# A change to a kernel

A Trainium2 kernel in raw Bass. Each change is traced through the code before it is run; then its result is given, and at the end why.

## The inputs

The reference program's inputs, by name, type and shape:

~~~text
x: float32 [1, 256, 512]
ctx_512: float32 [1, 4096, 128]
L0_xattn_Wq: float32 [2048, 512]
L0_xattn_w_kc_q: float32 [16, 128, 384]
L0_xattn_w_kc_kv: float32 [16, 128, 128]
L0_xattn_W_qr: float32 [16, 384, 64]
L0_xattn_W_kr: float32 [16, 128, 64]
L0_xattn_Wo: float32 [512, 2048]
L0_attn_ln_w: float32 [512]
L0_attn_ln_b: float32 [512]
L0_attn_W_in: float32 [512, 1536]
L0_attn_W_out: float32 [512, 512]
L0_ffn_w1: float32 [1408, 512]
L0_ffn_w2: float32 [512, 1408]
L0_ffn_w3: float32 [1408, 512]
~~~

## The kernel

This version passes the check below. Parts that the changes do not touch are left out, as marked.

~~~python
import concourse.bass as bass
from concourse import mybir
from contextlib import ExitStack
TOK = 256
TT = TOK // 128
DM = 512
DK = DM // 128
KEYS = 4096
DC = 128
XH = 16
HK = 128
DCQ = 384
QC = DCQ // 128
RR = 64
AH = 16
DH = DM // AH
# ... lines 17 to 23 left out
def program(nc, x_in, ctxT, kcos, ksin, qcos, qsin, wq, wkcq, wqr, wkr, wkv, wo,
            ln_w, ln_b, w_q, w_k, w_v, w_out, acos, asin, w1, w2, w3, out):
    f32, f32r, bf16, f16 = mybir.dt.float32, mybir.dt.float32r, mybir.dt.bfloat16, mybir.dt.float16
    ALU, ACT, AX = mybir.AluOpType, mybir.ActivationFunctionType, mybir.AxisListType
    KB = 1024
    EXLAG, LOLAG, AVLAG, CXLAG = 8, 16, 24, 32
    TURN, LAST = 48, 6
    KSCALE, QSCALE, PSCALE = 2.0 ** 15, 2.0 ** 15, 2.0 ** 15
    TINY = 1e-30
    NCH = KEYS // 512
    SPLIT_STEPS = (12, 14, 16, 17, 18, 19, 20, 21, 22, 23)
    PRODUCT_STEPS = (18, 19, 20, 21, 22, 23)
    EARLY = NCH
    STEPS = XH + 6
    QKV_BANK = ((4, 2, 3), (5, 6, 3))
# ... lines 39 to 41 left out
    with ctx:
        A = 16512
        B = A + 64 * KB
        C = B + 32 * KB
        D = C + 32 * KB
        EF = D + 32 * KB
        G = EF + 28 * KB
        def at(name, offset, shape, dt=f32):
            return nc.alloc_sbuf_tensor_at(name, shape, dt, offset=offset)
        WQG = 4
        wkcq_sb = at("wkcq_sb", A, [128, 2, WQG, DCQ])
# ... lines 53 to 68 stand in the diff
        KH = at("KH", B + 16 * KB, [128, KEYS], f16)
        KL = at("KL", B + 24 * KB, [128, KEYS], f16)
        split = at("split", C, [128, 4, 16, 2, 128], f16)
        QF = at("QF", D, [128, XH, TOK])
        pT16 = at("pT16", EF, [128, 4, 8, 2, 128], f16)
        wkv_sb = at("wkv_sb", EF + 16 * KB, [128, XH, HK])
# ... lines 75 to 78 left out
        wo_sb = [at(f"wo_sb{k}", o, [128, XH // 2, DM]) for k, o in enumerate((B, D + 16 * KB))]
        wo_lo = [at(f"wo_lo{k}", o, [128, XH // 2, DM], f32r) for k, o in enumerate((B, D + 16 * KB))]
        wo_hi = at("wo_hi", A, [128, XH, DM], f32r)
        winq_sb = at("winq_sb", C, [128, DK, DM])
        wink_sb = at("wink_sb", C + 8 * KB, [128, DK, DM])
        winv_sb = at("winv_sb", EF, [128, DK, DM])
        wout_sb = at("wout_sb", D, [128, FG, DM])
        h1 = at("h1", A + 54 * KB, [128, TT, DM])
        z1 = at("z1", A + 58 * KB, [128, TT, DM])
# ... lines 88 to 107 left out
        def small(name, shape, dt=f32):
            size = 4 if dt == f32 or dt == f32r else 2
            for n in shape[1:]:
                size *= n
            t = at(name, off[0], shape, dt)
            off[0] += (size + 31) // 32 * 32
            return t
# ... lines 115 to 118 left out
        qcur = at("qcur", shared, [128, 3, 2, TOK], f16)
# ... lines 120 to 127 left out
        qcos_sb = at("qcos_sb", tables, [128, QC * TOK])
        qsin_sb = at("qsin_sb", tables + 3 * KB, [128, QC * TOK])
# ... lines 130 to 137 left out
        nt = small("nt", [128, TT])
        mx = small("mx", [128, 3, 4])
        negm = small("negm", [128, 3])
# ... lines 141 to 149 stand in the diff
        qpart, qtotal, qunscale, qrec, qfac = [at(name, EF + 24 * KB + 64 * k, [128, XH]) for k, name in enumerate(
            ("qpart", "qtotal", "qunscale", "qrec", "qfac"))]
        qback = small("qback", [128, 3])
# ... lines 153 to 170 left out
        ps = ctx.enter_context(nc.psum_tensor("ps", [128, 8 * 512], f32))
        def bank(n, a=0, b=512):
            return ps[:, n * 512 + a:n * 512 + b]
        def sem(name):
            return ctx.enter_context(nc.semaphore(name))
# ... lines 176 to 193 left out
        dve_chain = sem("dve_chain")
# ... lines 195 to 211 left out
        kh_done = sem("kh_done")
        kl_done = sem("kl_done")
        kmul_done = sem("kmul_done")
        kr_done = sem("kr_done")
# ... lines 216 to 222 stand in the diff
        qtotal_done = sem("qtotal_done")
        qtotal_ps = sem("qtotal_ps")
# ... lines 225 to 234 stand in the diff
        qf_done = sem("qf_done")
        qhk_copied = sem("qhk_copied")
        qhk_done = sem("qhk_done")
# ... lines 238 to 240 left out
        qr_copied = sem("qr_copied")
        qr_done = sem("qr_done")
        qrope_done = sem("qrope_done")
# ... lines 244 to 259 left out
        wclip_done = sem("wclip_done")
        win_in = sem("win_in")
        wkv_in = sem("wkv_in")
# ... lines 263 to 269 stand in the diff
        wo_lo_done = sem("wo_lo_done")
        wout_in = sem("wout_in")
        wround_done = sem("wround_done")
# ... lines 273 to 284 left out
        ctx_in = [sem(f"ctx_in{k}") for k in range(2)]
        wo_in = [sem(f"wo_in{k}") for k in range(4)]
# ... lines 287 to 289 left out
        wqr_in = [sem(f"wqr_in{k}") for k in range(2)]
        wq_in = [sem(f"wq_in{k}") for k in range(XH // WQG)]
        def wait(eng, sem, value):
            if not isinstance(value, int) or value > 0:
                eng.wait_ge(sem, value)
        def attention_loop(eng, step, start, end):
# ... lines 296 to 299 left out
            with eng.Fori(2, LAST) as i:
                for s in range(TURN):
# ... lines 302 to 304 left out
        def global_step(i, s):
            return TURN * (i - 1) + 16 + s
# ... lines 307 to 313 left out
            return w[:, 2 * q // WQG % 2, :, first:first + 2 * HK]
        def score_bank(s):
            r, c = s // 8, s % 8 // 2
# ... lines 317 to 322 stand in the diff
            return w[h // (XH // 2)][:, h % (XH // 2), :]
        def k_rows(copy, t, a):
            part = slice(a * DH, (a + 1) * DH)
            return copy(kbd[part, a::HPG, t * 128:(t + 1) * 128], bank(t)[part, :].rearrange("p (g k) -> p g k", g=FG))
        block = ctx.enter_context(nc.Block())
        @block.sync
        def _(sp):
            def load_wq(g):
                if g >= 2:
                    sp.wait_ge(qhk_done, 2 * (g - 1))
# ... lines 333 to 336 left out
                sp.dma_start(wkcq_sb[:, g % 2], wkcq[:, g * WQG:(g + 1) * WQG, :]).then_inc(wkcq_in[g], 16)
            def load_ctx(n):
                if n >= 2:
# ... lines 340 to 371 stand in the diff
            load_wq(3)
            load_ctx(3)
            load_wkcq(3)
            for n in range(4, NCH):
                load_ctx(n)
            sp.wait_ge(qr_done, XH)
            sp.wait_ge(kl_done, NCH)
            for k in range(4):
                key = slice(k * 1024, (k + 1) * 1024)
# ... lines 381 to 391 stand in the diff
            sp.dma_start(acs[:, :, 1], asin).then_inc(lnp_in, 16)
            def turn_row(r):
                for c in range(4):
# ... lines 395 to 397 left out
                    part = split[:, split_slot(r, c // 2), c % 2 * 8:c % 2 * 8 + 8]
                    sp.dma_start_transpose(pT16[:, c].rearrange("p b x q -> p (b x) q"),
# ... lines 400 to 405 stand in the diff
            sp.dma_start(winv_sb[:, :, :], w_v).then_inc(win_in, 16)
            sp.dma_start(w1_sb[:, :], w1).then_inc(w1_in, 16)
# ... lines 408 to 416 left out
        def _(pool):
# ... lines 418 to 420 left out
            for m in (ident, identb):
                nc.gpsimd.affine_select(out=m[:, :], in_=m[:, :], compare_op=ALU.not_equal, fill=1.0, base=0,
# ... lines 423 to 434 stand in the diff
                    query_sum(p - 2)
# ... lines 436 to 444 stand in the diff
                if p != 3:
                    query_sum(p - 2)
            def head_queries(h):
                k = (h + 2) % 3
                pool.wait_ge(qfac_done, 1 if h < 2 else 2)
                wait(pool, scores_done, 8 * (h - 2))
                nc.gpsimd.tensor_scalar(qscaled[:, :], QF[:, h, :], qfac[:, h:h + 1], None, ALU.mult).then_inc(qscaled_done, 1)
                nc.gpsimd.tensor_copy(qback[:, k:k + 1], qunscale[:, h:h + 1]).then_inc(qcur_done, 1)
                pool.wait_ge(qscaled_done, h)
                nc.gpsimd.tensor_copy(qcur[:, k, 0], qscaled[:, :]).then_inc(qcur_done, 1)
                pool.wait_ge(qcur_done, 3 * h - 1)
                nc.gpsimd.tensor_tensor(qcur[:, k, 1], qscaled[:, :], qcur[:, k, 0], ALU.subtract).then_inc(qcur_done, 1)
                pool.wait_ge(qcur_done, 3 * h)
            def context_row(row):
                pool.wait_ge(acc_copied, row + 1)
                nc.gpsimd.tensor_tensor(ctx_rows[:, row, :], acc[:, row % 2, 0], acc[:, row % 2, 1], ALU.add)\
                    .then_inc(ctxc_done, 1)
            pool.wait_ge(qhk_done, XH // 2)
# ... lines 463 to 496 left out
        def _(pe):
            def transposes(dst, src, n, idn=ident):
                for c in range(n):
                    last = nc.tensor.transpose(dst[:, c * 128:(c + 1) * 128], src[:, c * 128:(c + 1) * 128], idn[:, :])
                return last
            def token_transposes(src, first, count):
                for t in range(TT):
                    for c in range(DK):
                        o = ps[:, first * 512 + c * TOK + t * 128:first * 512 + c * TOK + t * 128 + 128]
                        last = nc.tensor.transpose(o, src[:, t, c * 128:(c + 1) * 128], ident[:, :])
                last.then_inc(count, 1)
# ... lines 508 to 510 left out
                                     start=True, stop=True)
            pe.wait_ge(const_done, 4)
# ... lines 513 to 519 stand in the diff
                for a in range(2):
                    last = nc.tensor.matmul(bank(n % 2, a * TOK, (a + 1) * TOK), wkv_sb[:, 2 * n + a, :],
                                            ctx_c[:, 2 * n + a, :], start=True, stop=True)
                last.then_inc(ctxl_ps, 1)
            def output_product(t, h):
# ... lines 525 to 527 left out
                tok = slice(t * 128, (t + 1) * 128)
                nc.tensor.matmul(bank(2 + t), ctxl_hi[:, h, tok], wo_hi[:, h, :], start=(h == 0), stop=False)
                nc.tensor.matmul(bank(2 + t), ctxl_hi[:, h, tok], wo_part(wo_lo, h), start=False, stop=False)
                last = nc.tensor.matmul(bank(2 + t), ctxl_lo[:, h, tok], wo_hi[:, h, :], start=False, stop=(h == XH - 1))
                if h == XH - 1:
                    last.then_inc(xo_done, 1)
            def attention_step(i, s):
                if active(i, s, 0):
# ... lines 536 to 538 left out
                    if j == 0 and r % 2 == 0:
                        if first_row:
                            pe.wait_ge(qcur_first, 3)
                        else:
                            pe.wait_ge(qcur_done, 3 * (3 * i + r // 2 - 2))
                    if first_row:
                        pe.wait_ge(kh_done, j + 1)
                        pe.wait_ge(kl_done, j + 1)
                        if j == 0:
                            pe.wait_ge(qhk_copied, XH // 2)
                            pe.wait_ge(qfac_done, 1)
# ... lines 550 to 553 left out
                    if j % 2 == 0:
                        wait(pe, row_copied, 4 * row + j // 2 - 2)
                    o = bank(score_bank(s) + j % 2)
                    q = [qcur[:, r // 2, x, r % 2 * 128:r % 2 * 128 + 128] for x in range(2)]
                    key = slice(j * 512, (j + 1) * 512)
                    nc.tensor.matmul(o, q[0], KH[:, key], start=True, stop=False)
                    nc.tensor.matmul(o, q[0], KL[:, key], start=False, stop=False)
                    last = nc.tensor.matmul(o, q[1], KH[:, key], start=False, stop=True)
                    if j % 2 == 1:
                        last.then_inc(scores_done, 1)
                if active(i, s, AVLAG):
                    row, r = row_of(i, s, AVLAG)
                    b = (s - AVLAG) % 8
# ... lines 567 to 573 stand in the diff
                        pe.wait_ge(pt_in[b // 2], 16 * row + 16)
                    for k in range(4):
# ... lines 576 to 578 left out
                        last = nc.tensor.matmul(bank(6 + r % 2, 0, 128), VL[:, 4 * b + k, :], p[:, 0, :],
                                                start=False, stop=(b == 7 and k == 3))
                    last.then_inc(av_done, 1)
# ... lines 582 to 584 left out
                    output_product(0, PRODUCT_STEPS.index(s))
            def query_total(k):
# ... lines 587 to 593 stand in the diff
            token_transposes(z0, 0, zT_done)
            for p in range(STEPS):
                if p % 2 == 0 and p < XH:
                    q = p // 2
                    wait(pe, qhk_copied, q)
# ... lines 599 to 601 left out
                    for a in range(2):
                        head = slice(a * HK, (a + 1) * HK)
                        for c in range(DK):
# ... lines 605 to 610 left out
                            last = nc.tensor.matmul(o, lo, hT_hi[:, c, :], start=False, stop=(c == DK - 1))
                    last.then_inc(qhk_done, 1)
                h = p - 2
                if 0 <= h < XH:
# ... lines 615 to 617 left out
                    wait(pe, qrot_done, 5 * (h - 1))
                    for c in range(QC):
                        o = (2 + h % 2 * 2) * 512 + c * TOK
# ... lines 621 to 659 stand in the diff
                    if t == 0 and h == XH // 2:
                        value_product(XH // 2 - 1)
# ... lines 662 to 667 left out
            def project(t, j, chunks=range(DK)):
                w = (wink_sb, winq_sb, winv_sb)[j]
                pe.wait_ge(win_in, 48)
                for c in chunks:
                    if j == 0:
                        pe.wait_ge(hTn_done, t * DK + c + 1)
                    last = nc.tensor.matmul(bank(QKV_BANK[t][j]), hTn[:, c, t * 128:(t + 1) * 128], w[:, c, :],
                                            start=(c == 0), stop=(c == DK - 1))
                if c == DK - 1:
                    last.then_inc(qkv_done, 1)
# ... lines 678 to 697 left out
            def head_scores(u):
# ... lines 699 to 706 left out
                for a in range(2):
                    if u == 0:
                        pe.wait_ge(kbd_done[a], 2 * TT)
                    last = nc.tensor.matmul(bank(4 + u % 2 * 2 + a), qT[:, t, g, :],
# ... lines 711 to 770 left out
            def hidden_transposes(t):
                for k, (a, b) in enumerate(HPARTS):
                    pe.wait_ge(hb_done, 2 * t + k + 1)
                    wait(pe, hT_done, 2 * (t - 1) + k + 1)
                    for c in range(a // 128, b // 128):
                        o = bank(6 + k).bitcast(bf16)[:, c * 128 - a:(c + 1) * 128 - a]
                        last = nc.tensor.transpose(o, hb[:, t, c * 128:(c + 1) * 128], identb[:, :])
# ... lines 778 to 780 left out
            for t in range(TT):
                pe.wait_ge(h2T_done, t + 1)
                for j, w in enumerate((w1b, w3b)):
# ... lines 784 to 787 left out
                    for n in range(3):
                        a, b = n * 512, min((n + 1) * 512, FF)
                        for c in range(DK):
                            last = nc.tensor.matmul(bank(3 * j + n, 0, b - a), h2T[:, t, c * 128:(c + 1) * 128],
# ... lines 792 to 800 left out
            for t in range(TT):
# ... lines 802 to 807 left out
                for k, (a, b) in enumerate(HPARTS):
                    pe.wait_ge(hT_done, 2 * t + k + 1)
                    for c in range(a // 128, b // 128):
                        last = nc.tensor.matmul(bank(t), hT[:, t, c * 128:(c + 1) * 128], w2b[:, c * DM:(c + 1) * DM],
                                                start=(c == 0), stop=(c == FC - 1))
                last.then_inc(down_done, 1)
        @block.scalar
        def _(act):
# ... lines 816 to 821 left out
            def query_weight_high(q):
                act.wait_ge(wq_in[2 * q // WQG], 16)
                wait(act, qhk_done, q - 1)
                nc.scalar.activation(wq_hi[q % 2][:, :, :], wq_pair(wq_sb, q), ACT.Copy).then_inc(wq_hi_done, 1)
# ... lines 826 to 828 left out
            for b in range(2):
                nc.scalar.activation(hT_hi[:, 2 * b:2 * b + 2, :].rearrange("p c t -> p (c t)"), bank(b), ACT.Copy)\
                    .then_inc(hT_hi_done, 1)
            for p in range(STEPS):
                if p % 2 == 1 and p + 3 < XH:
                    query_weight_high((p + 3) // 2)
                if p % 2 == 0 and p < XH:
# ... lines 836 to 874 stand in the diff
            def accumulator_copy(row, par):
                act.wait_ge(av_done, 8 * row + 8)
                wait(act, ctxc_done, row - 1)
                nc.scalar.activation(acc[:, par].rearrange("p x q -> p (x q)"), bank(6 + par, 0, 256), ACT.Identity,
                                     scale=unscale[:, 0:1]).then_inc(acc_copied, 1)
            def attention_step(i, s):
                if s % 8 in (0, 1) and active(i, s, EXLAG):
                    row, r = row_of(i, s, EXLAG)
                    k, half = r % 3, s % 8
                    if half == 0:
                        act.wait_ge(negm_done, row + 1)
                    part = rows[:, k, half * 2048:(half + 1) * 2048]
                    nc.scalar.activation(part, part, ACT.Exp, bias=negm[:, k:k + 1],
                                         accum_out=zpart[:, k, half:half + 1]).then_inc(exp_done, 1)
                if s % 8 == 2 and active(i, s, CXLAG):
                    row, r = row_of(i, s, CXLAG)
                    accumulator_copy(row, r % 2)
                if s % 8 in (3, 4) and active(i, s, EXLAG):
                    row, r = row_of(i, s, EXLAG)
                    k, half = r % 3, s % 8 - 3
                    if half == 0:
                        act.wait_ge(rz_done, row + 1)
                    if isinstance(i, int) and row == 0:
                        act.wait_ge(qr_done, XH)
                    for c in range(2 * half, 2 * half + 2):
                        wait(act, pt_in[c], 16 * (row - 1))
                    nc.scalar.activation(split[:, split_slot(r, half), :, 0, :], rows[:, k, half * 2048:(half + 1) * 2048].rearrange(
                        "p (b k) -> p b k", k=128), ACT.Identity, scale=rz[:, k:k + 1]).then_inc(hi_done, 1)
                if last_turn(i) and s % 2 == 1 and 3 <= s < XH + 1:
                    context_high(s // 2 - 1)
                if last_turn(i) and s in SPLIT_STEPS:
                    output_weight_high(SPLIT_STEPS.index(s))
# ... lines 907 to 918 left out
            def abs_sum(j, c):
# ... lines 920 to 924 left out
                nc.scalar.activation(junk[:, 0:n], wf[:, c * n:(c + 1) * n], ACT.Abs,
                                     accum_out=wpart[:, j, c:c + 1]).then_inc(junk_done, 1)
# ... lines 927 to 1003 left out
        def _(dve):
            chain = [0]
            def link(ins):
                chain[0] += 1
                ins.then_inc(dve_chain, 1)
                dve.wait_ge(dve_chain, chain[0])
            roots, variances = [0], [0]
            def layernorm(src, dst, first=0, end=TT, in_psum=None, copied=None):
                tiles = slice(first, end)
                for t in range(first, end):
                    nc.vector.bn_stats(st[:, t, :], src[:, t, :] if in_psum is None else in_psum).then_inc(dve_chain, 1)
                chain[0] += end - first
                dve.wait_ge(dve_chain, chain[0])
# ... lines 1017 to 1021 left out
                nc.vector.tensor_scalar(ve[:, tiles], mv[:, tiles, 1], EPS, None, ALU.add).then_inc(dve_chain, 1)
                chain[0] += 1
                dve.wait_ge(dve_chain, chain[0])
                dve.wait_ge(sd_done, roots[0])
                link(nc.vector.reciprocal(rs[:, tiles], sd[:, tiles]))
                for t in range(first, end):
                    nc.vector.scalar_tensor_tensor(out=nt[:, t:t + 1], in0=rs[:, t:t + 1], scalar=ve[:, t:t + 1],
                                                   in1=rs[:, t:t + 1], op0=ALU.mult, op1=ALU.mult).then_inc(dve_chain, 1)
                chain[0] += end - first
                dve.wait_ge(dve_chain, chain[0])
                link(nc.vector.tensor_scalar(nt[:, tiles], nt[:, tiles], -0.5, 1.5, ALU.mult, ALU.add))
                link(nc.vector.tensor_tensor(rs[:, tiles], rs[:, tiles], nt[:, tiles], ALU.mult))
                for t in range(first, end):
                    if copied is not None:
# ... lines 1036 to 1043 stand in the diff
                dve.wait_ge(wq_hi_done, q + 1)
                nc.vector.tensor_tensor(wq_pair(wq_lo, q), wq_pair(wq_sb, q), wq_hi[q % 2][:, :, :].bitcast(f32),
                                        ALU.subtract).then_inc(wq_lo_done, 1)
            query_weight_low(0)
            for b in range(2):
                dve.wait_ge(hT_hi_done, b + 1)
                chunks = slice(2 * b, 2 * b + 2)
                nc.vector.tensor_tensor(hT_lo[:, chunks, :].rearrange("p c t -> p (c t)"), bank(b),
                                        hT_hi[:, chunks, :].rearrange("p c t -> p (c t)").bitcast(f32),
                                        ALU.subtract).then_inc(hT_lo_done, 1)
            def context_low(n):
                dve.wait_ge(ctxl_hi_done, n + 1)
                pair = slice(2 * n, 2 * n + 2)
                nc.vector.tensor_tensor(ctxl_lo[:, pair, :].rearrange("p h t -> p (h t)"), bank(n % 2),
                                        ctxl_hi[:, pair, :].rearrange("p h t -> p (h t)").bitcast(f32),
                                        ALU.subtract).then_inc(ctxl_lo_done, 1)
            def output_weight_low(h):
                dve.wait_ge(wo_hi_done, h + 1)
                nc.vector.tensor_tensor(wo_part(wo_lo, h), wo_part(wo_sb, h), wo_hi[:, h, :].bitcast(f32),
                                        ALU.subtract).then_inc(wo_lo_done, 1)
            def row_scale(row, k):
                dve.wait_ge(exp_done, 2 * row + 2)
                nc.vector.tensor_scalar(zsum[:, k:k + 1], zpart[:, k, 0:1], zpart[:, k, 1:2], 1.0 / PSCALE, ALU.add, ALU.mult)\
                    .then_inc(zsum_done, 1)
# ... lines 1068 to 1087 stand in the diff
                dve.wait_ge(qtotal_ps, k + 1)
                link(nc.vector.tensor_scalar(qunscale[:, a:b], bank((1, 7)[k], 0, b - a), TINY, 1.0 / QSCALE, ALU.max, ALU.mult))
                link(nc.vector.reciprocal(qrec[:, a:b], qunscale[:, a:b]))
                nc.vector.tensor_scalar(qfac[:, a:b], qrec[:, a:b], kinv[:, 0:1], None, ALU.mult).then_inc(qfac_done, 1)
            def attention_step(i, s):
                if s % 8 in (0, 2) and active(i, s, LOLAG):
                    row, r = row_of(i, s, LOLAG)
                    k, half = r % 3, s % 8 // 2
                    dve.wait_ge(hi_done, 2 * row + half + 1)
                    nc.vector.scalar_tensor_tensor(out=split[:, split_slot(r, half), :, 1, :],
                                                   in0=rows[:, k, half * 2048:(half + 1) * 2048].rearrange("p (b k) -> p b k", k=128),
                                                   scalar=rz[:, k:k + 1], in1=split[:, split_slot(r, half), :, 0, :],
                                                   op0=ALU.mult, op1=ALU.subtract).then_inc(lo_done, 1)
                if s % 2 == 1 and active(i, s, 0):
                    row, r = row_of(i, s, 0)
                    k, c = r % 3, s % 8 // 2
                    n = 4 * row + c
                    dve.wait_ge(scores_done, n + 1)
                    if isinstance(i, int) and i < 2:
                        if s == 33:
                            dve.wait_ge(qhk_done, XH // 2)
                        if s == 41:
                            dve.wait_ge(kh_done, NCH)
                            dve.wait_ge(kl_done, NCH)
                        if s == 1:
                            dve.wait_ge(qbig_done, XH)
                    nc.vector.tensor_scalar(rows[:, k, c * 1024:(c + 1) * 1024],
                                            ps[:, score_bank(s) * 512:(score_bank(s) + 2) * 512], qback[:, r // 2:r // 2 + 1], None,
                                            ALU.mult, ALU.max, accum_out=mx[:, k, c:c + 1]).then_inc(row_copied, 1)
                    if c == 3:
                        dve.wait_ge(row_copied, n + 1)
                        nc.vector.tensor_reduce(negm[:, k:k + 1], mx[:, k, :], AX.X, ALU.max, negate=True)\
                            .then_inc(negm_done, 1)
                if s % 8 == 3 and active(i, s, EXLAG):
                    row, r = row_of(i, s, EXLAG)
                    row_scale(row, r % 3)
                if last_turn(i) and s % 2 == 1 and 3 <= s < XH + 1:
                    context_low(s // 2 - 1)
                if last_turn(i) and s in SPLIT_STEPS:
                    output_weight_low(SPLIT_STEPS.index(s))
            for p in range(STEPS):
                if p % 2 == 0 and p + 2 < XH:
                    query_weight_low(p // 2 + 1)
                h = p - 2
                if 0 <= h < XH:
# ... lines 1133 to 1141 stand in the diff
                                                qsin_sb[:, a * TOK:(a + 1) * TOK], ALU.mult).then_inc(qrot_done, 1)
                    for a, b in ((0, 64), (64, 0)):
                        nc.vector.tensor_tensor(qrot[a:a + 64, h % 2, 2 * TOK:], ps[b:b + 64, o + 2 * TOK:o + 3 * TOK],
                                                qsin_sb[b:b + 64, 2 * TOK:], ALU.mult).then_inc(qrot_done, 1)
                if p % 2 == 0 and 0 <= (p - 4) // 2 < NCH:
                    n = (p - 4) // 2
# ... lines 1148 to 1175 stand in the diff
            for h in range(len(SPLIT_STEPS), XH):
                if h == 13:
                    context_low(XH // 2 - 1)
                output_weight_low(h)
            for t in range(TT):
                dve.wait_ge(xo_done, t + 1)
                nc.vector.tensor_tensor(x_sb[:, t, :], bank(2 + t), x_sb[:, t, :], ALU.add).then_inc(x1_done, 1)
# ... lines 1183 to 1186 left out
            def rotate(t, j):
                dve.wait_ge(qkn_done, 2 * t + j + 1)
                wait(dve, rot_done, 2 * t + j)
# ... lines 1190 to 1193 left out
                nc.vector.tensor_tensor(a, src, cos, ALU.mult).then_inc(dve_chain, 1)
                for e in range(2):
                    sin = acs[:, t, 1, e::2].unsqueeze(1).broadcast_to([128, AH, ROT // 2])
                    nc.vector.tensor_tensor(b[:, :, e::2], src[:, :, 1 - e::2], sin, ALU.mult).then_inc(dve_chain, 1)
                chain[0] += 3
                dve.wait_ge(dve_chain, chain[0])
                nc.vector.tensor_tensor(src, a, b, ALU.add).then_inc(rot_done, 1)
# ... lines 1201 to 1383 left out
~~~

## The check

Each version is built for the chip and then run in the instruction-level simulator with its race detector on. The run must end, and the outputs must be finite and agree with the reference within bounds. A version can fail by a data race, a semaphore race, a deadlock, NaN or inf, wrong values, a read of memory that it has not written, or a refusal by the build. The simulator fills memory that was never written with NaN and refuses most reads of bytes that still belong to an earlier tile. The race detector takes semaphore waits and drains, with what follows from them, as order. Queue order serves between TensorE's matmuls and transposes, except in the row-tile case below; on another engine it does not order a compute instruction's write after an earlier compute instruction's read, whatever the distance. It also counts as data races, when nothing orders them, two engines on one PSUM bank and 32-partition quadrant, reads included; two matmuls from different row tiles of one tiling mode into one bank and quadrant; and two Pool instructions in which different Q7 cores both read or both write the same 16 partitions, the cores being counted from each operand's start partition. A wait on an engine's compute instruction covers its earlier compute instructions. Most reads of SBUF or PSUM bytes last written under another tensor's name are refused, padding included.

## Change 1, to the kernel above

~~~diff
--- before.py
+++ after.py
@@ -53,16 +53,17 @@
         wq_sb = at("wq_sb", A + 16 * KB, [128, 2, DK, WQG * HK])
         wq_lo = at("wq_lo", A + 16 * KB, [128, 2, DK, WQG * HK], f32r)
         stage = at("stage", A + 36 * KB, [128, 2, 3, 512])
-        qrope = at("qrope", A + 48 * KB, [128, 2, QC * TOK])
-        qrot = at("qrot", A + 54 * KB, [128, 2, QC * TOK])
+        qrot = at("qrot", A + 48 * KB, [128, 2, QC * TOK])
         hT_lo = at("hT_lo", A + 60 * KB, [128, DK, TOK], f32r)
         qhk = at("qhk", B, [128, XH, TOK])
-        wqr_sb = at("wqr_sb", C, [128, 2, XH // 2 * QC, 2 * RR])
+        wqr_sb = at("wqr_sb", C, [128, 2, XH // 2 * QC, RR])
+        qrope = at("qrope", C + 12 * KB, [128, 4, QC * TOK])
         wq_hi = [at(f"wq_hi{k}", C + (24 + 4 * k) * KB, [128, DK, 2 * HK], f32r) for k in range(2)]
         keys = at("keys", D + 16 * KB, [128, KEYS])
         qrT = at("qrT", EF, [128, 2, TOK])
-        absolute = at("absolute", EF + 4 * KB, [128, KEYS // 2], bf16)
-        wkr_sb = at("wkr_sb", EF + 16 * KB, [128, XH, DC])
+        absolute = at("absolute", EF + 4 * KB, [128, 512], bf16)
+        qabsolute = at("qabsolute", EF + 6 * KB, [128, TOK], bf16)
+        wkr_sb = at("wkr_sb", EF + 16 * KB, [128, XH // 2, DC])
         rows = at("rows", A, [128, 3, KEYS])
         VH = at("VH", A + 48 * KB, [128, KEYS // 128, 128], f16)
         VL = at("VL", A + 56 * KB, [128, KEYS // 128, 128], f16)
@@ -141,9 +142,8 @@
         zpart = small("zpart", [128, 3, 2])
         zsum = small("zsum", [128, 3])
         rz = small("rz", [128, 3])
-        kpart = small("kpart", [128, 2])
+        kpart = small("kpart", [128, NCH])
         ksum = small("ksum", [128, 1])
-        kswap = small("kswap", [128, 1])
         kinv = small("kinv", [128, 1])
         kscale = small("kscale", [128, 1])
         unscale = small("unscale", [128, 1])
@@ -216,7 +216,6 @@
         lnp_in = sem("lnp_in")
         lo_done = sem("lo_done")
         kabs_done = sem("kabs_done")
-        keys_in = sem("keys_in")
         kscale_done = sem("kscale_done")
         qpart_done = sem("qpart_done")
         qscaled_done = sem("qscaled_done")
@@ -225,10 +224,10 @@
         qfac_done = sem("qfac_done")
         v_in = sem("v_in")
         negm_done = sem("negm_done")
-        pads_zero = sem("pads_zero")
         prob_done = sem("prob_done")
         qT_done = sem("qT_done")
         qabs_done = sem("qabs_done")
+        qabs_read = sem("qabs_read")
         qbig_done = sem("qbig_done")
         qcur_done = sem("qcur_done")
         qcur_first = sem("qcur_first")
@@ -263,7 +262,6 @@
         wq_hi_done = sem("wq_hi_done")
         wq_lo_done = sem("wq_lo_done")
         wkr_in = sem("wkr_in")
-        wkr_zero = sem("wkr_zero")
         wmagic_done = sem("wmagic_done")
         wmean_done = sem("wmean_done")
         wo_hi_done = sem("wo_hi_done")
@@ -317,6 +315,8 @@
             return (r + 2 + c) % 3 * 2
         def last_turn(i):
             return isinstance(i, int) and i == LAST
+        def absorbed(a):
+            return bank(6, TOK, 2 * TOK) if a == 0 else bank(7, 0, TOK)
         def split_slot(r, half):
             return r % 2 * 2 + half
         def wo_part(w, h):
@@ -340,32 +340,28 @@
                     sp.wait_ge(kr_done, n - 1)
                 blk = slice(n * 512, (n + 1) * 512)
                 s = stage[:, n % 2]
+                sp.dma_start(keys[:, blk], ctxT[:, blk]).then_inc(ctx_in[n % 2], 16)
                 sp.dma_start(s[0:64, 0], ctxT[64:128, blk]).then_inc(ctx_in[n % 2], 16)
                 sp.dma_start(s[64:128, 0], ctxT[0:64, blk]).then_inc(ctx_in[n % 2], 16)
                 sp.dma_start(s[:, 1], kcos[:, blk]).then_inc(ctx_in[n % 2], 16)
                 sp.dma_start(s[:, 2], ksin[:, blk]).then_inc(ctx_in[n % 2], 16)
             def load_wqr(k):
                 part = slice(k * XH // 4 * QC, (k + 1) * XH // 4 * QC)
-                sp.dma_start(wqr_sb[:, 0, part, 0:RR], wqr[:, 0, part]).then_inc(wqr_in[k], 16)
-                sp.dma_start(wqr_sb[:, 1, part, RR:], wqr[:, 1, part]).then_inc(wqr_in[k], 16)
+                sp.dma_start(wqr_sb[:, 0, part], wqr[:, 0, part]).then_inc(wqr_in[k], 16)
+                sp.dma_start(wqr_sb[:, 1, part], wqr[:, 1, part]).then_inc(wqr_in[k], 16)
             sp.dma_start(x_sb[:, :, :], x_in.rearrange("(t p) d -> p t d", p=128)).then_inc(x_loaded, 16)
             load_wq(0)
             load_wkcq(0)
             sp.dma_start(qcos_sb[:, :], qcos).then_inc(qtab_in, 16)
             sp.dma_start(qsin_sb[:, :], qsin).then_inc(qtab_in, 16)
             load_wq(1)
-            sp.wait_ge(pads_zero, 2)
             load_wqr(0)
-            for k in range(2):
-                half_keys = slice(k * KEYS // 2, (k + 1) * KEYS // 2)
-                sp.dma_start(keys[:, half_keys], ctxT[:, half_keys]).then_inc(keys_in, 16)
             load_ctx(0)
-            sp.wait_ge(wkr_zero, 2)
-            sp.dma_start(wkr_sb[0:RR, 0::2, :], wkr[:, 0::2]).then_inc(wkr_in, 16)
-            sp.dma_start(wkr_sb[RR:, 1::2, :], wkr[:, 1::2]).then_inc(wkr_in, 16)
+            sp.dma_start(wkr_sb[0:RR], wkr[:, 0::2]).then_inc(wkr_in, 16)
+            sp.dma_start(wkr_sb[RR:], wkr[:, 1::2]).then_inc(wkr_in, 16)
             load_wkcq(1)
+            load_ctx(1)
             load_wq(2)
-            load_ctx(1)
             load_wkcq(2)
             load_ctx(2)
             load_wqr(1)
@@ -381,11 +377,7 @@
                 sp.dma_start_transpose(VH[:, 8 * k:8 * k + 8, :], KH[:, key]).then_inc(v_in, 16)
                 sp.dma_start_transpose(VL[:, 8 * k:8 * k + 8, :], KL[:, key]).then_inc(v_in, 16)
             sp.wait_ge(qabs_done, XH // 2)
-            sp.dma_start(wkv_sb[:, :, :], wkv).then_inc(wkv_in, 16)
             sp.wait_ge(qbig_done, XH)
-            for k in range(4):
-                part = slice(k % 2 * XH // 4, (k % 2 + 1) * XH // 4)
-                sp.dma_start(wo_sb[k // 2][:, part, :], wo[:, k * XH // 4:(k + 1) * XH // 4, :]).then_inc(wo_in[k], 16)
             sp.dma_start(lnp[:, 0], ln_w).then_inc(lnp_in, 16)
             sp.dma_start(lnp[:, 1], ln_b).then_inc(lnp_in, 16)
             sp.dma_start(acs[:, :, 0], acos).then_inc(lnp_in, 16)
@@ -400,6 +392,11 @@
                                            part.rearrange("p b x k -> p (b x k)")).then_inc(pt_in[c], 16)
             for r in range(2 * XH):
                 turn_row(r)
+                if 1 <= r <= XH:
+                    sp.dma_start(wo_part(wo_sb, r - 1), wo[:, r - 1, :]).then_inc(wo_in[(r - 1) // 4], 16)
+                if XH + 2 <= r < XH + 6:
+                    heads = slice((r - XH - 2) * XH // 4, (r - XH - 1) * XH // 4)
+                    sp.dma_start(wkv_sb[:, heads, :], wkv[:, heads, :]).then_inc(wkv_in, 16)
             sp.wait_ge(av_done, 16 * XH)
             sp.dma_start(wink_sb[:, :, :], w_k).then_inc(win_in, 16)
             sp.dma_start(winq_sb[:, :, :], w_q).then_inc(win_in, 16)
@@ -423,12 +420,10 @@
                                         pattern=[[-1, 128]], channel_multiplier=1).then_inc(const_done, 1)
             nc.gpsimd.memset(ones[:, :], 1.0).then_inc(const_done, 1)
             nc.gpsimd.memset(eps[:, :], EPS).then_inc(const_done, 1)
-            nc.gpsimd.memset(wqr_sb[:, 0, :, RR:], 0.0).then_inc(pads_zero, 1)
-            nc.gpsimd.memset(wqr_sb[:, 1, :, 0:RR], 0.0).then_inc(pads_zero, 1)
             def query_sum(h):
                 if 0 <= h < XH:
                     pool.wait_ge(qrot_done, 5 * (h + 1))
-                    nc.gpsimd.tensor_tensor(qrope[:, h % 2], qrope[:, h % 2], qrot[:, h % 2],
+                    nc.gpsimd.tensor_tensor(qrope[:, h % 4], qrope[:, h % 4], qrot[:, h % 2],
                                             ALU.add).then_inc(qrope_done, 1)
             for p in range(STEPS):
                 if p == 3:
@@ -436,9 +431,7 @@
                 if p % 2 == 1 and 0 <= (p - 3) // 2 < NCH:
                     n = (p - 3) // 2
                     s = stage[:, n % 2]
-                    if n == 0:
-                        pool.wait_ge(kabs_done, 2)
-                    pool.wait_ge(ctx_in[n % 2], 64 * (n // 2 + 1))
+                    pool.wait_ge(ctx_in[n % 2], 80 * (n // 2 + 1))
                     key = keys[:, n * 512:(n + 1) * 512]
                     nc.gpsimd.tensor_tensor(key, key, s[:, 1], ALU.mult).then_inc(kmul_done, 1)
                     nc.gpsimd.tensor_tensor(s[:, 0], s[:, 0], s[:, 2], ALU.mult).then_inc(kmul_done, 1)
@@ -513,7 +506,7 @@
             keep_busy(14, 2)
             def value_product(n):
                 if n == 0:
-                    pe.wait_ge(wkv_in, 16)
+                    pe.wait_ge(wkv_in, 64)
                     pe.wait_ge(row_copied, 8 * XH)
                 pe.wait_ge(ctxc_done, 4 * n + 4)
                 wait(pe, ctxl_lo_done, n - 1)
@@ -567,7 +560,7 @@
                     if isinstance(i, int) and row == 0 and b == 0:
                         pe.wait_ge(v_in, 16 * 8)
                         pe.wait_ge(qfac_done, 2)
-                        pe.wait_ge(qf_done, XH // 2)
+                        pe.wait_ge(qf_done, XH)
                     if b == 0:
                         wait(pe, acc_copied, row - 1)
                     if b % 2 == 0:
@@ -587,7 +580,7 @@
                 heads = ((0, 2), (2, XH))[k]
                 pe.wait_ge(qtotal_done, k + 1)
                 if k == 1:
-                    pe.wait_ge(qf_done, XH // 2)
+                    pe.wait_ge(qpart_done, XH)
                 nc.tensor.matmul(bank((1, 7)[k], 0, heads[1] - heads[0]), ones[:, :], qtotal[:, heads[0]:heads[1]],
                                  start=True, stop=True).then_inc(qtotal_ps, 1)
             pe.wait_ge(z_done, TT)
@@ -621,39 +614,35 @@
                         last = nc.tensor.matmul(ps[:, o:o + TOK], wkcq_sb[:, h // WQG % 2, h % WQG, c * 128:(c + 1) * 128],
                                                 qhk[:, h, :], start=True, stop=True)
                     last.then_inc(qbig_done, 1)
-                if p in (XH + 3, XH + 4):
-                    attention_step(0, 32 + 2 * (p - XH) - 4)
-                    attention_step(0, 32 + 2 * (p - XH) - 3)
-                if p == 8:
-                    query_total(0)
-                h = p - 4
-                if 0 <= h < XH:
+                h = p - 5
+                if h % 2 == 0 and 0 <= h < XH:
                     if h % (XH // 2) == 0:
                         pe.wait_ge(wqr_in[h // (XH // 2)], 32)
-                    pe.wait_ge(qrope_done, h + 1)
-                    if h % 2 == 0:
-                        wait(pe, qr_copied, h // 2)
+                    pe.wait_ge(qrope_done, h + 2)
+                    wait(pe, qpart_done, h - 2)
                     for c in range(QC):
-                        last = nc.tensor.matmul(bank(6, 0, TOK), wqr_sb[:, h % 2, h // 2 * QC + c, :],
-                                                qrope[:, h % 2, c * TOK:(c + 1) * TOK],
-                                                start=(h % 2 == 0 and c == 0), stop=(h % 2 == 1 and c == QC - 1))
-                    last.then_inc(qr_done, 1)
+                        for a in range(2):
+                            last = nc.tensor.matmul(ps[a * RR:(a + 1) * RR, 6 * 512:6 * 512 + TOK],
+                                                    wqr_sb[:, a, h // 2 * QC + c, :],
+                                                    qrope[:, (h + a) % 4, c * TOK:(c + 1) * TOK],
+                                                    start=(c == 0), stop=(c == QC - 1))
+                    last.then_inc(qr_done, 2)
                 n = p - 6
                 if n >= 0 and n % 2 == 0 and n < XH:
                     if n == 0:
                         pe.wait_ge(wkr_in, 32)
                     pe.wait_ge(qr_copied, n // 2 + 1)
-                    wait(pe, qf_done, n // 2)
+                    wait(pe, qpart_done, n)
                     for a in range(2):
-                        last = nc.tensor.matmul(bank(7, a * TOK, (a + 1) * TOK), wkr_sb[:, n + a, :], qrT[:, n // 2 % 2, :],
+                        part = slice(a * RR, (a + 1) * RR)
+                        last = nc.tensor.matmul(absorbed(a), wkr_sb[part, n // 2, :], qrT[part, n // 2 % 2, :],
                                                 start=True, stop=True)
                     last.then_inc(qabs_done, 1)
-                if p == XH + 1:
-                    attention_step(0, 32)
-                    attention_step(0, 33)
-            attention_step(0, 38)
-            query_total(1)
-            attention_step(0, 39)
+            query_total(0)
+            for s in range(TURN - 16, TURN - 16 + EARLY):
+                if s == TURN - 16 + EARLY - 2:
+                    query_total(1)
+                attention_step(0, s)
             attention_loop(pe, attention_step, EARLY, AVLAG)
             for t in range(TT):
                 for h in range(len(PRODUCT_STEPS) if t == 0 else 0, XH):
@@ -836,39 +825,44 @@
                     act.wait_ge(qhk_done, p // 2 + 1)
                     nc.scalar.activation(qhk[:, p:p + 2, :].rearrange("p h t -> p (h t)"), bank(0), ACT.Copy)\
                         .then_inc(qhk_copied, 1)
-                if p == XH - 1:
-                    act.wait_ge(qhk_done, XH // 2)
-                    act.wait_ge(qfac_done, 1)
-                    nc.scalar.activation(qcur[:, 2, 0], QF[:, 0, :], ACT.Identity, scale=qfac[:, 0:1]).then_inc(qcur_first, 1)
-                if p in (1, 2):
-                    act.wait_ge(keys_in, 32)
-                    if p == 2:
-                        act.wait_ge(kabs_done, 1)
-                    nc.scalar.activation(absolute[:, :], keys[:, (p - 1) * KEYS // 2:p * KEYS // 2], ACT.Abs,
-                                         accum_out=kpart[:, p - 1:p]).then_inc(kabs_done, 1)
-                if p % 2 == 0 and 0 <= (p - 4) // 2 < NCH:
-                    n = (p - 4) // 2
-                    act.wait_ge(kr_done, n + 1)
-                    act.wait_ge(kscale_done, 1)
-                    key = slice(n * 512, (n + 1) * 512)
-                    nc.scalar.activation(KH[:, key], keys[:, key], ACT.Identity, scale=kscale[:, 0:1]).then_inc(kh_done, 1)
+                n = p - 6
+                if n >= 0 and n % 2 == 0 and n < XH:
+                    act.wait_ge(qabs_done, n // 2 + 1)
+                    for a in range(2):
+                        nc.scalar.activation(QF[:, n + a, :], absorbed(a), ACT.Copy).then_inc(qf_done, 1)
+                        wait(act, qpart_done, n + a)
+                        nc.scalar.activation(qabsolute[:, :], absorbed(a), ACT.Abs, accum_out=qpart[:, n + a:n + a + 1])\
+                            .then_inc(qpart_done, 1)
                 n = p - 5
                 if n >= 0 and n % 2 == 0 and n < XH:
                     act.wait_ge(qr_done, n + 2)
                     wait(act, qabs_done, n // 2 - 1)
                     nc.scalar.activation(qrT[:, n // 2 % 2, :], bank(6, 0, TOK), ACT.Copy).then_inc(qr_copied, 1)
-                n = p - 6
-                if n >= 0 and n % 2 == 0 and n < XH:
-                    act.wait_ge(qabs_done, n // 2 + 1)
-                    nc.scalar.activation(QF[:, n:n + 2, :].rearrange("p h t -> p (h t)"), bank(7), ACT.Copy)\
-                        .then_inc(qf_done, 1)
+                if p % 2 == 0 and 0 <= (p - 4) // 2 < NCH:
+                    n = (p - 4) // 2
+                    act.wait_ge(kr_done, n + 1)
+                    wait(act, kabs_done, n)
+                    key = slice(n * 512, (n + 1) * 512)
+                    nc.scalar.activation(absolute[:, :], keys[:, key], ACT.Abs, accum_out=kpart[:, n:n + 1])\
+                        .then_inc(kabs_done, 1)
+            def key_high(n):
+                act.wait_ge(kscale_done, 1)
+                key = slice(n * 512, (n + 1) * 512)
+                nc.scalar.activation(KH[:, key], keys[:, key], ACT.Identity, scale=kscale[:, 0:1]).then_inc(kh_done, 1)
+            key_high(0)
+            key_high(1)
+            act.wait_ge(qhk_done, XH // 2)
+            act.wait_ge(qfac_done, 1)
+            nc.scalar.activation(qcur[:, 2, 0], QF[:, 0, :], ACT.Identity, scale=qfac[:, 0:1]).then_inc(qcur_first, 1)
+            for n in range(2, NCH):
+                key_high(n)
             def context_high(n):
                 act.wait_ge(ctxl_ps, n + 1)
                 nc.scalar.activation(ctxl_hi[:, 2 * n:2 * n + 2, :].rearrange("p h t -> p (h t)"), bank(n % 2), ACT.Copy)\
                     .then_inc(ctxl_hi_done, 1)
             def output_weight_high(h):
                 if h % 4 == 0:
-                    act.wait_ge(wo_in[h // 4], 16)
+                    act.wait_ge(wo_in[h // 4], 64)
                 if h in (0, XH // 2):
                     act.wait_ge(lo_done, 4 * XH - 4 if h == 0 else 4 * XH - 2)
                 nc.scalar.activation(wo_hi[:, h, :], wo_part(wo_sb, h), ACT.Copy).then_inc(wo_hi_done, 1)
@@ -1036,8 +1030,6 @@
                         dve.wait_ge(copied, t + 1)
                     nc.vector.tensor_scalar(dst[:, t, :], src[:, t, :], mv[:, t, 0:1], rs[:, t:t + 1],
                                             ALU.subtract, ALU.mult).then_inc(z_done, 1)
-            nc.vector.memset(wkr_sb[RR:, 0::2, :], 0.0).then_inc(wkr_zero, 1)
-            nc.vector.memset(wkr_sb[0:RR, 1::2, :], 0.0).then_inc(wkr_zero, 1)
             dve.wait_ge(x_loaded, 16)
             layernorm(x_sb, z0)
             def query_weight_low(q):
@@ -1068,20 +1060,15 @@
                 dve.wait_ge(zsum_done, row + 1)
                 nc.vector.reciprocal(rz[:, k:k + 1], zsum[:, k:k + 1]).then_inc(rz_done, 1)
             def key_scale():
-                dve.wait_ge(kabs_done, 2)
-                link(nc.vector.tensor_tensor(ksum[:, :], kpart[:, 0:1], kpart[:, 1:2], ALU.add))
-                nc.vector.tensor_copy(kswap[0:64, :], ksum[64:128, :]).then_inc(dve_chain, 1)
-                nc.vector.tensor_copy(kswap[64:128, :], ksum[0:64, :]).then_inc(dve_chain, 1)
-                chain[0] += 2
-                dve.wait_ge(dve_chain, chain[0])
-                link(nc.vector.tensor_tensor(ksum[:, :], ksum[:, :], kswap[:, :], ALU.add))
+                dve.wait_ge(kabs_done, NCH)
+                link(nc.vector.tensor_reduce(ksum[:, :], kpart[:, :], AX.X, ALU.add))
                 link(nc.vector.tensor_scalar(kinv[:, :], ksum[:, :], TINY, 1.0 / KSCALE, ALU.max, ALU.mult))
                 nc.vector.reciprocal(kscale[:, :], kinv[:, :]).then_inc(kscale_done, 1)
                 nc.vector.tensor_scalar(unscale[:, :], kinv[:, :], 1.0 / PSCALE, None, ALU.mult).then_inc(kscale_done, 1)
                 dve.wait_ge(kscale_done, 2)
             def query_part(k):
                 heads = slice(*((0, 2), (2, XH))[k])
-                dve.wait_ge(qpart_done, (1, XH // 2)[k])
+                dve.wait_ge(qpart_done, (2, XH)[k])
                 nc.vector.tensor_scalar(qtotal[:, heads], qpart[:, heads], kinv[:, 0:1], None, ALU.mult).then_inc(qtotal_done, 1)
             def query_factor(k):
                 a, b = ((0, 2), (2, XH))[k]
@@ -1133,9 +1120,10 @@
                     if h == 0:
                         dve.wait_ge(qtab_in, 32)
                     dve.wait_ge(qbig_done, h + 1)
-                    wait(dve, qr_done, h - 1)
+                    wait(dve, qr_done, h - 3)
+                    wait(dve, qrope_done, h - 1)
                     o = (2 + h % 2 * 2) * 512
-                    nc.vector.tensor_tensor(qrope[:, h % 2], ps[:, o:o + QC * TOK], qcos_sb[:, :], ALU.mult)\
+                    nc.vector.tensor_tensor(qrope[:, h % 4], ps[:, o:o + QC * TOK], qcos_sb[:, :], ALU.mult)\
                         .then_inc(qrot_done, 1)
                     for a, b in ((0, 1), (1, 0)):
                         nc.vector.tensor_tensor(qrot[:, h % 2, a * TOK:(a + 1) * TOK], ps[:, o + b * TOK:o + (b + 1) * TOK],
@@ -1148,28 +1136,30 @@
                     dve.wait_ge(kmul_done, 2 * n + 2)
                     key = slice(n * 512, (n + 1) * 512)
                     nc.vector.tensor_tensor(keys[:, key], keys[:, key], stage[:, n % 2, 0], ALU.add).then_inc(kr_done, 1)
-                    if n == 0:
-                        key_scale()
-                    dve.wait_ge(kh_done, n + 1)
-                    nc.vector.scalar_tensor_tensor(out=KL[:, key], in0=keys[:, key], scalar=kscale[:, 0:1], in1=KH[:, key],
-                                                   op0=ALU.mult, op1=ALU.subtract).then_inc(kl_done, 1)
-                if p in (XH + 2, XH + 3, XH + 4):
-                    attention_step(0, 32 + 2 * (p - XH) - 3)
-                n = p - 6
-                if n >= 0 and n % 2 == 0 and n < XH:
-                    dve.wait_ge(qf_done, n // 2 + 1)
-                    nc.vector.tensor_reduce(qpart[:, n:n + 2], QF[:, n:n + 2, :], AX.X, ALU.add,
-                                            apply_absolute_value=True).then_inc(qpart_done, 1)
-                if p == 7:
-                    query_part(0)
-                if p == 9:
-                    query_factor(0)
-                    link(nc.vector.tensor_copy(qback[:, 2:3], qunscale[:, 0:1]))
-                if p == XH:
-                    dve.wait_ge(qcur_first, 1)
-                    nc.vector.scalar_tensor_tensor(out=qcur[:, 2, 1], in0=QF[:, 0, :], scalar=qfac[:, 0:1], in1=qcur[:, 2, 0],
-                                                   op0=ALU.mult, op1=ALU.subtract).then_inc(qcur_first, 2)
+            def key_low(n):
+                key = slice(n * 512, (n + 1) * 512)
+                dve.wait_ge(kh_done, n + 1)
+                nc.vector.scalar_tensor_tensor(out=KL[:, key], in0=keys[:, key], scalar=kscale[:, 0:1], in1=KH[:, key],
+                                               op0=ALU.mult, op1=ALU.subtract).then_inc(kl_done, 1)
+            key_scale()
+            query_part(0)
+            key_low(0)
+            query_factor(0)
+            link(nc.vector.tensor_copy(qback[:, 2:3], qunscale[:, 0:1]))
+            key_low(1)
+            dve.wait_ge(qcur_first, 1)
+            nc.vector.scalar_tensor_tensor(out=qcur[:, 2, 1], in0=QF[:, 0, :], scalar=qfac[:, 0:1], in1=qcur[:, 2, 0],
+                                           op0=ALU.mult, op1=ALU.subtract).then_inc(qcur_first, 2)
+            key_low(2)
+            key_low(3)
+            attention_step(0, 33)
             query_part(1)
+            key_low(4)
+            key_low(5)
+            attention_step(0, 35)
+            key_low(6)
+            key_low(7)
+            attention_step(0, 37)
             attention_step(0, 39)
             query_factor(1)
             attention_loop(dve, attention_step, EARLY, AVLAG)
~~~

### Trace

1. Hunks in order.
- Buffers: `qrot` moves to A+48K. `wqr_sb` shrinks to `RR` columns. `qrope` becomes four slots at C+12K. `absolute` shrinks, `qabsolute` is new at EF+6K, and `wkr_sb` becomes [128, 8, 128].
- Small tiles and semaphores: `kpart` is [128, NCH]; `kswap`, `keys_in`, `pads_zero` and `wkr_zero` go; `qabs_read` is added.
- `absorbed(a)`: bank 6 columns 256-511, or bank 7 columns 0-255.
- Sync: keys come per block (five DMAs, 80 counts), weights are unpadded, `load_ctx(1)` is earlier, and `wo` and `wkv` load inside the turn rows.
- Pool: `qrope[:, h % 4]`, wait 80, the two pad memsets removed.
- PE: `qr` work is done in pairs at odd p as two 64-column tiles. `wkr` products use 64-row operands. Steps 32-39 follow the loop.
- ACT: `QF` copies and absolute sums come from `absorbed(a)`, key sums per block, and `key_high` after the loop.
- DVE: `key_scale`, `query_part` and `key_low` after the loop; `qrope` slots by h % 4; the `wkr_sb` memsets removed.

2. Space. `wqr_sb` holds 2·24·64·4 = 12 KiB at C..C+12K. `qrope` holds 4·768·4 = 12 KiB at C+12K..C+24K. `wq_hi` starts at C+24K, so nothing overlaps. `absolute` takes 1 KiB at EF+4K and `qabsolute` 512 B at EF+6K. `wkr_sb` takes 8·128·4 = 4 KiB at EF+16K, under the `qpart` group at EF+24K. All disjoint.

3. Are the unpadded bytes all written? `wqr_sb[:, 0, part]` and `wqr_sb[:, 1, part]` cover both halves, and `wqr_in` reaches 32. `wkr_sb[0:RR]` and `wkr_sb[RR:]` cover all partitions, and `wkr_in` reaches 32. The removed memsets take their waits `pads_zero` and `wkr_zero` with them.

4. Key blocks. Each `load_ctx` gives five increments of 16, and Pool waits `80 * (n // 2 + 1)`: 80 for n=0 and 1, 160 for n=2. Loading n=2 waits `kr_done` 1, so the two rounds on one semaphore do not mix. ACT sums block n after `kr_done` n+1 into `kpart[:, n:n + 1]`, and `wait(act, kabs_done, n)` orders the rewrite of `absolute`. Count 8 matches `kabs_done, NCH`.

5. Ring of `qrope`. DVE at h writes slot h % 4 after `wait(dve, qr_done, h - 3)`. At h=4 the value is 1, met by the pair's increment of 2, so head 0 has been read. At h=7 the value is 4, which covers head 3. `qrot` is rewritten after `qrope_done` h-1, so Pool's reads of h-2 are done. Closed.

6. New matmul forms. The `qr` pair writes `ps[a * RR:(a + 1) * RR, ...]` with K=128. Its two column tiles are partitions 0-63 and 64-127, hence different quadrants. By the Trainium skill's PSUM page a start clears only the quadrants written, so interleaving a and c keeps both groups' bits. The `wkr` products have K=64 at partitions 0 and 64, two row tiles. They write bank 6 for a=0 and bank 7 for a=1, so row tiles never share a bank. Legal.

7. Who else touches bank 6? PE writes columns 0-255 (`qr`) and 256-511 (`absorbed(0)`). ACT reads both parts: `qrT` from `bank(6, 0, TOK)`, and `QF` plus `qabsolute` from `absorbed(0)`. The bank counts whole, whatever the columns. First direction: `absorbed(0)` written while ACT reads columns 0-255 for `qrT`. `pe.wait_ge(qr_copied, n // 2 + 1)` stands in front of the product, so that direction is ordered.

8. Second direction: the next `qr` pair written while ACT reads `absorbed(0)`. The PE order by p is:
- p=5: `qr` for h=0.
- p=6: products n=0, then `qabs_done` 1.
- p=7: `qr` for h=2, with `wait(pe, qpart_done, h - 2)`.

At h=2 the value is 0, and `wait` issues nothing for 0. ACT at p=6 waits `qabs_done` 1, then reads bank 6 twice, for `QF[:, 0, :]` and for `qpart` column 0. The end of that second read is `qpart_done` 1. Nothing in this wait demands it.

9. Does the trip repeat? At h=4 (p=9) the wait is 2. Products n=2 were issued at p=8, and their bank 6 readers end at `qpart_done` 3. At h=14 (p=19) the wait is 12, while products n=12 at p=18 have their bank 6 readers ending at 13. The value is short on every trip. Worse, the product block for n=h-2 already waited `qpart_done` n, the same number, so the `qr` wait adds nothing.

10. Could another wait order it at p=7?
- `qrope_done` h+2 = 4 comes from Pool's sum for head 3. That follows `qrot_done` 20, DVE work at its p=5, and PE's `qbig` for h=3.
- DVE up to p=5 waits on ACT only through `hT_hi_done` and `wq_hi_done`. `query_weight_low(p // 2 + 1)` at p=4 is q=3, so it needs `wq_hi_done` 4, which ACT gives at p=3. The layernorm waits belong to the start.
- PE's `qbig` at p=7 (h=5) waits `qrot_done` 20, already covered.
- `qhk_copied` at PE p=6 is 3, from ACT p=4.
- Lines 615-617 are left out. They belong to the `qbig` block for h=5, whose visible input `qhk` was copied at ACT p=4.

None of the printed waits reaches ACT's p=6 reads.

11. So the `qr` matmuls for h=2 write bank 6, all four quadrants, with ACT's reads of bank 6 unordered. The Trainium skill's PSUM page calls a TensorE write and a ScalarE read of one bank and quadrant a collision even at disjoint columns. The check counts it as a data race.

12. Would something stop the run sooner? After the loop PE runs `query_total(0)`, needing `qtotal_done` 1 from DVE after `key_scale`, which needs `kabs_done` 8 from ACT's loop. Met. ACT's `key_high(0)` and `key_high(1)` need only `kscale_done`; then `qfac_done` 1 comes from `query_factor(0)` after `key_low(0)`. Met. PE steps 32 and 33 need `kl_done` 1 and 2 and `qcur_first` 3, all before DVE's step 33. `query_total(1)` before step 38 needs `query_part(1)`, which follows DVE step 33, whose scores PE gave at step 33. No cycle.

13. Moved DMAs. `wo` rows go to B, over `qhk`, after `qbig_done` 16, and to D+16K, over `keys`, after `kl_done` 8. Four per `wo_in` give 64, and ACT waits 64. `wkv` pieces follow `qabs_done` 8, and the four give 64 for PE's wait. `query_total(1)` writes bank 7 after `qpart_done` 16, so ACT's reads are over. Closed.

14. Weighing: layout, counts and progress hold. The fault is the short `qpart_done` value in front of the `qr` pair, first at h=2. It is a missing order on bank 6, independent of schedule for a detector that follows waits. The forecast is a data race in PSUM bank 6 between TensorE and ScalarE; what could soften it is an unseen wait in the omitted `qbig` lines.

Verdict before the run: it fails with a data race (chance of passing: 7 in 100).

### Result

The version failed with a data race.

~~~text
PsumBankConflict: PSUM bank conflict (core 0): PE WRITE(ps) and the earlier Activation READ(ps) both use PSUM bank 6, partitions 0-31, and nothing orders them: the earlier instruction is Activation instruction #17 and engine PE is only synchronized with Activation instructions through #14.
Prior Instruction I-3476 : ACT Activation out=[dt.bfloat16@qabsolute_63_set:[[256, 128], [1, 256]], dt.float32@qpart_139_set:[[16, 128], [1, 1]]] in=[dt.float32@ps_set+3328:[[4096, 128], [1, 256]], 0, 1, 0] func=ActivationFunctionType.Abs  update:S[qpart_done]++1
Current Instruction I-1132 :  PE Matmult wait:S[qrope_done]>=4 out=[dt.float32@ps_set+3072:[[4096, 64], [1, 256]]] in=[dt.float32@qrope_57_set+1536:[[3072, 128], [1, 256]], dt.float32@wqr_sb_56_set+192:[[3072, 128], [1, 64]]] start_tensor_calc=True stop_tensor_calc=False tile_size=(128, 64) tile_position=(0, 0) 
~~~

## Trying a fix

Steps 8 and 9 found this fault. Activation #17 is the `Abs` read at `ps_set+3328`; PE's write at 3072 is `qr` for h=2, carrying only `qrope_done` >= 4. The `qpart_done` value must be h - 1 to cover the bank 6 reads of products h - 2.

~~~diff
--- before.py
+++ after.py
@@ -620,5 +620,5 @@
                         pe.wait_ge(wqr_in[h // (XH // 2)], 32)
                     pe.wait_ge(qrope_done, h + 2)
-                    wait(pe, qpart_done, h - 2)
+                    wait(pe, qpart_done, h - 1)
                     for c in range(QC):
                         for a in range(2):
~~~

At h=2 the wait is 1, reached by the `Abs` of `absorbed(0)`, and it covers the earlier `QF` copy. At h=14 it is 13; at h=0 it emits nothing. ACT reaches that count from products PE issued one p earlier, so no cycle appears. The second `Abs` reads bank 7 and need not be awaited. No space or count moves. The remaining risk is a later fault hidden by the first, in the moved loads or in left-out lines. Chance of passing: 83 in 100.

The patched version passed the check.

The run confirms that the patched version has no missing order on bank 6 or elsewhere that the check reports; it was not run on a chip. The patch cures the fault: from h=2 to h=14 the pair now waits for both ACT reads of `absorbed(0)`, and not for the second `Abs`, on bank 7. It holds that pair, and the PE work queued behind it, until those reads end, and it keeps the whole layout of the change.

## Why change 1 failed

The rule comes from the check and the Trainium skill's PSUM page: a TensorE write and a ScalarE read of one bank and quadrant collide, even at disjoint columns. In the kernel before change 1 these products went to bank 7 alone, away from the `qr` products in bank 6. If the PE write and the ACT read overlap on hardware, the run's result is harmed: the page measures an error and wrong data read.

The trace in hindsight. Steps 8 to 11 decided it. Step 9 is false in "The value is short on every trip": at h=0 no `absorbed(0)` product has yet been issued, so it is short on seven of the eight trips, h=2 to 14. Recounted and standing: `qrope_done` 4 from `qrot_done` 20, `qhk_copied` 3 from ACT p=4, and `qpart_done` 1, 3 and 13. Step 10 left lines 615-617 open; the message closes that doubt, since it finds nothing that orders PE after the read. The pass of the patched version agrees with the closings in steps 12 and 13. No second fault showed.

To carry over. When a change places a second product in a PSUM bank and quadrant that another product already uses, check that each matmul into them is ordered, by its own wait or an earlier one, after the other engine's last read of the other product's columns. Compute the wait's value on the first trip where such a read exists; in this kernel's `wait`, a value of 0 emits no wait at all.
